# A change to a kernel

A Trainium2 kernel in raw Bass. Each change is traced through the code before it is run; then its result is given, and at the end why.

## The inputs

From the reference program:

~~~python
kernel_name = 'mk_flamingo_gated_d1_seqx_r4_b8c6f4'
~~~

The reference program's inputs, by name, type and shape:

~~~text
x: float32 [128, 128, 256]
ctx_1024: float32 [128, 128, 256]
g_xattn: float32 [1]
g_ffn: float32 [1]
L0_xattn_Wq: float32 [256, 256]
L0_xattn_bq: float32 [256]
L0_xattn_Wk: float32 [256, 256]
L0_xattn_bk: float32 [256]
L0_xattn_Wv: float32 [256, 256]
L0_xattn_bv: float32 [256]
L0_xattn_Wo: float32 [256, 256]
L0_xattn_bo: float32 [256]
L0_ffn_w_gate: float32 [1024, 256]
L0_ffn_w_up: float32 [1024, 256]
L0_ffn_w_down: float32 [256, 1024]
~~~

## The kernel

This version passes the check below. Parts that the changes do not touch are left out, as marked.

~~~python
import concourse.bass as bass
from concourse import mybir
from contextlib import ExitStack
F32 = mybir.dt.float32
F32R = mybir.dt.float32r
F16 = mybir.dt.float16
BF16 = mybir.dt.bfloat16
ALU = mybir.AluOpType
ACT = mybir.ActivationFunctionType
AX = mybir.AxisListType
P = 128
BANK = 512
HI, LO = 0, 1
# ... lines 14 to 20 left out
def flamingo_block(nc, x, ctx_in, g_x, g_f, wq, bq, wk, bk, wv, bv, wo, bo, w_gate, w_up, w_down, out):
    N_SEQ, T, D = x.shape
    INNER = w_gate.shape[0]
    HEADS, HD = 16, D // 16
    DC = D // P
    IC = INNER // P
    HPC = P // HD
    VW = 32
    HALF = INNER // 2
    PAIRS = N_SEQ // 2
    assert T == P and DC == 2 and HALF == BANK and PAIRS > 6
    SCALE = float(HD) ** -0.5
    es = ExitStack()
    with es:
        def sb(name, shape, dt=F32):
            return es.enter_context(nc.sbuf_tensor(name, shape, dt))
        def sem(name):
            return es.enter_context(nc.semaphore(name))
        psum = es.enter_context(nc.psum_tensor("psum", [P, 8 * BANK], F32))
        def bank(b, n=1):
            return psum[:, b * BANK:(b + n) * BANK]
        ident = sb("ident", [P, P])
# ... lines 43 to 48 left out
        w_t = [sb(f"w_t{n}", [P, 2, DC, D], F32R) for n in range(4)]
# ... lines 50 to 55 left out
        bq_c = sb("bq_c", [P, DC])
        bk_c = sb("bk_c", [P, DC])
        bv_c = sb("bv_c", [P, DC])
        bv_b = sb("bv_b", [P, DC, P])
        bo_b = sb("bo_b", [P, D])
        bo_eff = sb("bo_eff", [P, D])
        gates = sb("gates", [P, 2])
        tgates = sb("tgates", [P, 2])
        wabs = sb("wabs", [P, 3])
        wmean = sb("wmean", [P, 3])
        wscale = sb("wscale", [P, 3])
        cst = sb("cst", [P, 4])
# ... lines 68 to 77 stand in the diff
        k_blk = sb("k_blk", [P, 2, DC, 2, HPC, P], F32R)
        v_sb = sb("v_sb", [P, 2, HEADS, VW])
        prob = sb("prob", [P, HEADS, P])
        prob_t = sb("prob_t", [P, HEADS, P])
        o_raw = sb("o_raw", [P, 4 * P])
        o_n = sb("o_n", [P, D])
        o_t = sb("o_t", [P, 2, DC, P], F32R)
        row_max = sb("row_max", [P, HEADS])
        row_rcp = sb("row_rcp", [P, HEADS])
        x1 = sb("x1", [P, 2, D])
# ... lines 88 to 108 left out
        w_hi = sem("w_hi")
        w_lo = sem("w_lo")
# ... lines 111 to 120 left out
        with nc.Block() as block:
# ... lines 122 to 131 left out
            def _(act):
                with nc.allow_non_contiguous_dma(reason="a few hundred bias values"):
                    for dst, src in ((bq_c, bq), (bk_c, bk), (bv_c, bv)):
                        act.dma_start(dst[:, :], src.rearrange("(c p) -> p c", p=P)).then_inc(b_in, 16)
                act.dma_start(bo_b[:, :], bo.rearrange("(a d) -> a d", a=1).to_broadcast((P, D))).then_inc(b_in, 16)
                for n, g in enumerate((g_x, g_f)):
                    act.dma_start(gates[:, n:n + 1], g.rearrange("(a d) -> a d", a=1).to_broadcast((P, 1))).then_inc(b_in, 16)
                act.wait_ge(b_in, 6 * 16)
                nc.scalar.activation(tgates[:, :], gates[:, :], ACT.Tanh).then_inc(tg_done, 1)
# ... lines 141 to 148 stand in the diff
                nc.gpsimd.memset(causal[:, :], 0.0).then_inc(made, 1)
                pool.wait_ge(made, 2)
                nc.gpsimd.affine_select(out=ident[:, :], in_=ones[:, :], compare_op=ALU.is_equal, fill=0.0, base=0,
                                        pattern=[[1, P]], channel_multiplier=-1).then_inc(made, 1)
                pool.wait_ge(made, 3)
                nc.gpsimd.tensor_copy(ident16[:, :], ident[:, :])
                nc.gpsimd.tensor_copy(identb[:, :], ident[:, :])
# ... lines 156 to 165 left out
            def _(pe):
# ... lines 167 to 181 left out
                for n in range(3):
# ... lines 183 to 188 left out
                    for k in range(IC):
                        for c in range(DC):
                            if n < 2:
                                src, at = g_tern[:, n, k * D + c * P:k * D + (c + 1) * P], c * INNER + k * P
                            else:
                                src, at = g_tern[:, n, c * INNER + k * P:c * INNER + (k + 1) * P], k * D + c * P
                            last = nc.tensor.transpose(dst[:, at:at + P], src, ident16[:, :])
                    last.then_inc(g_tr, 1)
            @block.vector
            def _(dve):
                steps = [0]
                def link(ins):
                    steps[0] += 1
# ... lines 202 to 207 stand in the diff
                    nc.vector.tensor_reduce(out=wabs[:, n:n + 1], in_=g_nat[:, n, :], axis=AX.X, op=ALU.add,
                                            apply_absolute_value=True).then_inc(abs_done, 1)
# ... lines 210 to 220 stand in the diff
                nc.vector.scalar_tensor_tensor(out=bo_eff[:, :], in0=bo_b[:, :], scalar=tgates[:, 0:1],
                                               in1=bank(4)[:, 0:D], op0=ALU.mult, op1=ALU.add)
                dve.wait_ge(abs_mm, 1)
                link(nc.vector.tensor_scalar(wmean[:, :], bank(5)[:, 0:3], 1.0 / (INNER * D), QUANT_MIN, ALU.mult, ALU.max))
                link(nc.vector.reciprocal(wscale[:, :], wmean[:, :]))
                link(nc.vector.tensor_scalar(cst[:, 0:1], wmean[:, 0:1], 0.5 / QMAX, None, ALU.mult))
                link(nc.vector.tensor_scalar(cst[:, 1:2], cst[:, 0:1], wmean[:, 1:2], 1.0 / QMAX, ALU.mult, ALU.mult))
                link(nc.vector.tensor_scalar(cst[:, 2:3], wmean[:, 2:3], tgates[:, 1:2], 1.0 / QMAX, ALU.mult, ALU.mult))
                for n in range(3):
                    v = g_nat[:, n, :]
                    link(nc.vector.tensor_scalar(v, v, wscale[:, n:n + 1], 1.0, ALU.mult, ALU.min))
                    link(nc.vector.tensor_scalar(v, v, -1.0, ROUND32, ALU.max, ALU.add))
                    nc.vector.tensor_scalar(g_tern[:, n, :], v, -ROUND32, None, ALU.add).then_inc(tern, 1)
                for n, dst in enumerate((wg_t, wu_t, wd_t)):
                    dve.wait_ge(g_tr, n + 1)
                    nc.vector.tensor_copy(dst[:, :, :].rearrange("p a b -> p (a b)"),
                                          bank((6, 0, 2)[n], 2).bitcast(F16)).then_inc(g_ev, 1)
# ... lines 238 to 244 stand in the diff
        ln1_sm = sem("ln1_sm")
        ln1_rs = sem("ln1_rs")
        xn_ok = sem("xn_ok")
        xn_tr, xn_hi, xn_lo = sem("xn_tr"), sem("xn_hi"), sem("xn_lo")
        k_mm, k_hi, k_lo = sem("k_mm"), sem("k_hi"), sem("k_lo")
        q_mm, q_hi, q_lo = sem("q_mm"), sem("q_hi"), sem("q_lo")
        v_mm, v_ok = sem("v_mm"), sem("v_ok")
# ... lines 252 to 258 stand in the diff
        pv_mm = [sem("pv_mm0"), sem("pv_mm1")]
        o_ok = sem("o_ok")
        on_tr, on_rc, on_ok = sem("on_tr"), sem("on_rc"), sem("on_ok")
        ot_tr, ot_hi, ot_lo = sem("ot_tr"), sem("ot_hi"), sem("ot_lo")
        xo_mm, x1_ok = sem("xo_mm"), sem("x1_ok")
        ln2_st, ln2_ag, ln2_sm, ln2_rs, xc_ok = sem("ln2_st"), sem("ln2_ag"), sem("ln2_sm"), sem("ln2_rs"), sem("xc_ok")
        xs_1, xs_2, xs_3, xs_4 = sem("xs_1"), sem("xs_2"), sem("xs_3"), sem("xs_4")
        xq_ok, xq_tr, xqt_ok = sem("xq_ok"), sem("xq_tr"), sem("xqt_ok")
# ... lines 267 to 272 left out
        dn_mm, y_ok = sem("dn_mm"), sem("y_ok")
        S_B = [bank(0, 2), bank(2, 2)]
        GATE, UP = bank(4), bank(5)
# ... lines 276 to 282 stand in the diff
        def wait(eng, s, value):
            if not isinstance(value, int) or value > 0:
                eng.wait_ge(s, value)
        held = sem("held")
# ... lines 287 to 295 stand in the diff
                return self.even + (4 - 2 * back)
        def sections(even, first=0, last=0):
            n = even if isinstance(even, int) else None
            got = []
            for s in range(2):
                t = None if n is None else n + s
                got.append(Section(
                    even, s,
                    proj=n is None or n // 2 + 1 < PAIRS,
                    attn=t is None or 0 <= t < N_SEQ,
# ... lines 306 to 312 stand in the diff
                for c in sections(2 * i):
                    body(c)
            with eng.Fori(4, 2 * (PAIRS - 2), 2) as even:
                for c in sections(even):
                    body(c)
            for i in range(PAIRS - 2, PAIRS + 2):
                for c in sections(2 * i):
                    body(c)
        with nc.Block() as block:
# ... lines 322 to 357 stand in the diff
                    sp.wait_ge(y_st[s], 32 * PAIRS)
            @block.tensor
            def _(pe):
                def scores(c, half):
                    if half == 0:
                        pe.wait_ge(q_hi, c.even + 2)
                        pe.wait_ge(q_lo, c.even + 2)
                        pe.wait_ge(kb_ld, c.even * (8 * HPC) + 16 * HPC)
                    wait(pe, p_ok[half], c.tile(1))
                    for b in range(2):
                        dst = S_B[half][:, b * BANK:(b + 1) * BANK]
# ... lines 369 to 372 left out
                        last = nc.tensor.matmul(dst, identb[:, :], causal[:, :], start=False, stop=True)
                    last.then_inc(s_mm[half], 1)
                def probs_t(c, half):
                    pe.wait_ge(s_exp[half], c.tile(0))
                    for n in range(HPC):
                        last = nc.tensor.transpose(S_B[half][:, n * P:(n + 1) * P], prob[:, HPC * half + n, :], ident[:, :])
                    last.then_inc(p_tr[half], 1)
                def values(c, half):
# ... lines 381 to 388 stand in the diff
                        last = nc.tensor.matmul(B6[VW * j:VW * (j + 1), g * P:(g + 1) * P], v_sb[:, c.s, n, :],
                                                prob_t[:, n, :], start=True, stop=True)
                    last.then_inc(pv_mm[half], 1)
                def out_natural(c):
                    pe.wait_ge(o_ok, c.tile(1))
                    for g in range(4):
                        last = nc.tensor.transpose(B6[:, g * P:(g + 1) * P], o_raw[:, g * P:(g + 1) * P], ident[:, :])
                    last.then_inc(on_tr, 1)
                def out_t(c):
                    pe.wait_ge(on_ok, c.tile(1))
                    for ic in range(DC):
                        last = nc.tensor.transpose(OT_PS[:, ic * P:(ic + 1) * P], o_n[:, ic * P:(ic + 1) * P], ident[:, :])
                    last.then_inc(ot_tr, 1)
                def out_proj(c):
                    pe.wait_ge(ot_hi, c.tile(1))
                    pe.wait_ge(ot_lo, c.tile(1))
                    wait(pe, y_ok, c.tile(3))
                    n = 0
                    for ic in range(DC):
                        for a, w in TERMS:
                            last = nc.tensor.matmul(XO_PS, o_t[:, a, ic, :], w_t[3][:, w, ic, :],
                                                    start=n == 0, stop=n == 3 * DC - 1)
                            n += 1
                    last.then_inc(xo_mm, 1)
                def inputs_t(c):
                    if c.s == 0:
                        pe.wait_ge(c_ld, c.even * 16 + 64)
                        src, done = c_in, ctx_tr
# ... lines 417 to 447 stand in the diff
                            for a, w in TERMS:
                                last = nc.tensor.matmul(B7[:, s * D:(s + 1) * D], c_t[:, a, ic, s * P:(s + 1) * P],
                                                        w_t[2][:, w, ic, :], start=n == 0, stop=n == 3 * DC - 1)
                                n += 1
                    last.then_inc(v_mm, 2)
                def gate_up(c, half):
# ... lines 454 to 459 stand in the diff
                        for ic in range(DC):
                            last = nc.tensor.matmul(dst, xq_t[:, ic, :], w[:, ic, half * HALF:(half + 1) * HALF],
                                                    start=ic == 0, stop=ic == DC - 1)
                    last.then_inc(gu_mm[half], 1)
                def hidden_t(c):
                    pe.wait_ge(hq_ok, c.tile(3))
                    for k in range(IC):
                        last = nc.tensor.transpose(T16[:, k * P:(k + 1) * P], hq[:, k * P:(k + 1) * P], ident16[:, :])
                    last.then_inc(h_tr, 1)
                def down(c):
# ... lines 470 to 477 stand in the diff
                def quant_t(c):
                    pe.wait_ge(xq_ok, c.tile(2))
                    wait(pe, h_ok[1], c.tile(3))
                    for ic in range(DC):
                        last = nc.tensor.transpose(XQ16[:, ic * P:(ic + 1) * P], xq[:, ic * P:(ic + 1) * P], ident16[:, :])
                    last.then_inc(xq_tr, 1)
                def body(c):
                    if c.attn:
# ... lines 486 to 530 stand in the diff
                    nc.scalar.copy(prob_t[:, HPC * half:HPC * (half + 1), :].rearrange("p h k -> p (h k)"),
                                   S_B[half]).then_inc(p_ok[half], 1)
                def tanh(c, half):
# ... lines 534 to 536 left out
                    wait(act, gu_ok[half], c.tile(3))
                    nc.scalar.activation(th[:, half, :], GATE, ACT.Tanh, scale=sm[:, c.s, 4:5]).then_inc(th_ok[half], 1)
                def out_t(c):
# ... lines 540 to 565 stand in the diff
                def values(c):
                    act.wait_ge(pv_mm[1], c.tile(0))
                    wait(act, on_tr, c.tile(1))
                    nc.scalar.copy(o_raw[:, :], B6).then_inc(o_ok, 1)
                def project_v(c):
                    act.wait_ge(v_mm, c.pair(0))
                    nc.scalar.copy(v_sb[:, :, :, 0:HD].rearrange("p s h d -> p (s h) d"),
                                   B7.rearrange("p (a d) -> p a d", d=HD)).then_inc(v_ok, 2)
                def quant_t(c):
                    act.wait_ge(xq_tr, c.tile(2))
                    nc.scalar.activation(xq_t[:, :, :].rearrange("p c t -> p (c t)"), XQ16[:, 0:D], ACT.Copy,
                                         bias=-ROUND16).then_inc(xqt_ok, 1)
                def body(c):
                    if c.ffn:
                        quant_t(c)
# ... lines 581 to 623 stand in the diff
                    nc.vector.reciprocal(row_rcp[:, :], on[:, :, HD]).then_inc(on_rc, 1)
                    dve.wait_ge(on_rc, c.tile(1))
                    wait(dve, ot_tr, c.tile(2))
                    nc.vector.tensor_tensor(o_n[:, :].rearrange("p (h d) -> p h d", d=HD), on[:, :, 0:HD],
                                            row_rcp[:, :].unsqueeze(2).to_broadcast((P, HEADS, HD)), ALU.mult).then_inc(on_ok, 1)
                def gated(c, half):
                    dve.wait_ge(th_ok[half], c.tile(2))
                    wait(dve, h_ok[half], c.tile(3))
                    nc.vector.scalar_tensor_tensor(out=gu[:, half, :], in0=th[:, half, :], scalar=1.0, in1=UP,
                                                   op0=ALU.add, op1=ALU.mult).then_inc(gu_ok[half], 1)
                    dve.wait_ge(gu_ok[half], c.tile(2))
                    wait(dve, hq_ok, c.tile(3))
                    nc.vector.tensor_tensor(h[:, half, :], gu[:, half, :], GATE, ALU.mult).then_inc(h_ok[half], 1)
                def out_t(c):
# ... lines 638 to 653 stand in the diff
                    hold(dve)
                    nc.vector.bn_aggr(out=mv2[:, :], in_=st2[:, :]).then_inc(ln2_ag, 1)
                    dve.wait_ge(ln2_ag, c.tile(1))
                    wait(dve, xc_ok, c.tile(2))
                    nc.vector.tensor_scalar(ln2[:, 1:2], mv2[:, 1:2], LN_EPS, None, ALU.add)
                    nc.vector.tensor_scalar(ln2[:, 0:1], mv2[:, 0:1], -1.0, None, ALU.mult).then_inc(ln2_sm, 1)
                def row_scales(c):
# ... lines 661 to 671 left out
                    nc.vector.tensor_scalar(sm[:, t, 3:4], sm[:, t, 2:3], ln2[:, 2:3], QMAX, ALU.mult, ALU.mult).then_inc(xs_4, 1)
                def hidden_scales(c):
                    t = c.s
                    nc.vector.tensor_scalar(sm[:, t, 5:6], sm[:, t, 1:2], sm[:, t, 1:2], cst[:, 1:2], ALU.mult, ALU.mult).then_inc(hs_0, 1)
# ... lines 676 to 680 left out
                    nc.vector.tensor_scalar(sm[:, t, 7:8], sm[:, t, 6:7], sm[:, t, 5:6], QUANT_MIN, ALU.mult, ALU.max).then_inc(hs_2, 1)
                    dve.wait_ge(hs_2, c.tile(2))
                    nc.vector.reciprocal(sm[:, t, 8:9], sm[:, t, 7:8]).then_inc(hs_3, 1)
# ... lines 684 to 696 stand in the diff
                    dve.wait_ge(hs_5, c.tile(3))
                    wait(dve, y_st[t], c.even * 16 + (32 * c.s - 64))
                    nc.vector.scalar_tensor_tensor(out=y[:, t, :], in0=DOWN, scalar=sm[:, t, 10:11], in1=x1[:, t, :],
                                                   op0=ALU.mult, op1=ALU.add).then_inc(y_ok, 1)
                def first_norm(c):
                    dve.wait_ge(x_ld, c.even * 16 + 64)
                    wait(dve, xn_ok, c.pair(1))
                    for s in range(2):
                        nc.vector.bn_stats(out=st1[:, s, :], in_=x_in[:, s, :]).then_inc(ln1_st, 1)
                    dve.wait_ge(ln1_st, c.pair(0))
                    hold(dve)
                    for s in range(2):
                        nc.vector.bn_aggr(out=mv1[:, s, :], in_=st1[:, s, :]).then_inc(ln1_ag, 1)
                    dve.wait_ge(ln1_ag, c.pair(0))
                    nc.vector.tensor_scalar(ln1[:, :, 0], mv1[:, :, 0], -1.0, None, ALU.mult)
                    nc.vector.tensor_scalar(ln1[:, :, 1], mv1[:, :, 1], LN_EPS, None, ALU.add).then_inc(ln1_sm, 2)
# ... lines 713 to 750 stand in the diff
                        nc.gpsimd.tensor_tensor(ln1[:, s, 2:3], ln1[:, s, 1:2], minus_half[:, :], ALU.pow).then_inc(ln1_rs, 1)
                    pool.wait_ge(ln1_rs, c.pair(0))
                    wait(pool, xn_tr, c.pair(1))
                    hold(pool)
                    for s in range(2):
                        nc.gpsimd.tensor_scalar(xn[:, s, :], x_in[:, s, :], ln1[:, s, 0:1], ln1[:, s, 2:3],
                                                ALU.add, ALU.mult).then_inc(xn_ok, 1)
                def centre(c):
                    t = 1 - c.s
                    pool.wait_ge(ln2_sm, c.tile(1))
                    wait(pool, xs_4, c.tile(2))
# ... lines 762 to 764 left out
                def quantise(c):
                    t = 1 - c.s
                    pool.wait_ge(xs_4, c.tile(1))
                    wait(pool, xq_tr, c.tile(2))
                    hold(pool)
                    nc.gpsimd.tensor_scalar(xq[:, :], xc[:, :], sm[:, t, 3:4], ROUND16, ALU.mult, ALU.add).then_inc(xq_ok, 1)
                def quantise_hidden(c):
                    pool.wait_ge(hs_4, c.tile(2))
                    wait(pool, h_tr, c.tile(3))
                    hold(pool)
                    nc.gpsimd.tensor_scalar(hq[:, :], h[:, :, :].rearrange("p a b -> p (a b)"), sm[:, c.s, 9:10], ROUND16,
                                            ALU.mult, ALU.add).then_inc(hq_ok, 1)
                def split(whole, parts, hi_ok, lo_ok, c):
                    hi, lo = parts
# ... lines 779 to 813 stand in the diff
def kernel(**inputs):
    import numpy as np
# ... lines 816 to 827 left out
~~~

## The check

Each version is built for the chip and then run in the instruction-level simulator with its race detector on. The run must end, and the outputs must be finite and agree with the reference within bounds. A version can fail by a data race, a semaphore race, a deadlock, NaN or inf, wrong values, a read of memory that it has not written, or a refusal by the build. The simulator fills memory that was never written with NaN and refuses most reads of bytes that still belong to an earlier tile.

## Change 1, to the kernel above

~~~diff
--- before.py
+++ after.py
@@ -68,10 +68,13 @@
         x_in = sb("x_in", [P, 2, D])
         c_in = sb("c_in", [P, 2, D])
         xb = sb("xb", [P, 2, D])
+        x_res = sb("x_res", [P, 2, D])
         xn = sb("xn", [P, 2, D])
+        x_f = sb("x_f", [P, DC * 2 * P])
         xn_t = sb("xn_t", [P, 2, DC, 2 * P], F32R)
         c_f = sb("c_f", [P, DC * 2 * P])
         c_t = sb("c_t", [P, 2, DC, 2 * P], F32R)
+        q_f = sb("q_f", [P, DC * 2 * P])
         q_t = sb("q_t", [P, 2, DC, 2, P], F32R)
         k_f = sb("k_f", [P, DC * 2 * P])
         k_t = sb("k_t", [P, 2, DC, 2, P], F32R)
@@ -141,8 +144,8 @@
                 act.wait_ge(tg_done, 1)
                 for n in range(4):
                     act.wait_ge(w_tr, n + 1)
-                    nc.scalar.activation(w_t[n][:, HI].rearrange("p c o -> p (c o)"), bank(n), ACT.Copy if n < 3 else ACT.Identity,
-                                         scale=1.0 if n < 3 else tgates[:, 0:1]).then_inc(w_hi, 1)
+                    nc.scalar.activation(w_t[n][:, HI].rearrange("p c o -> p (c o)"), bank(n), ACT.Identity,
+                                         scale=(SCALE, 1.0, 1.0, tgates[:, 0:1])[n]).then_inc(w_hi, 1)
             @block.gpsimd
             def _(pool):
                 nc.gpsimd.memset(ones[:, :], 1.0).then_inc(made, 1)
@@ -202,6 +205,7 @@
                     ins.then_inc(dset, 1)
                     dve.wait_ge(dset, steps[0])
                 dve.wait_ge(b_in, 6 * 16)
+                link(nc.vector.tensor_scalar(bq_c[:, :], bq_c[:, :], SCALE, None, ALU.mult))
                 nc.vector.tensor_copy(bv_b[:, :, :], bv_c[:, :].unsqueeze(2).to_broadcast((P, DC, P))).then_inc(bvb_done, 1)
                 for n in range(3):
                     dve.wait_ge(g_in[n], 16)
@@ -210,11 +214,8 @@
                 for n in range(4):
                     dve.wait_ge(w_hi, n + 1)
                     lo, hi = (w_t[n][:, part].rearrange("p c o -> p (c o)") for part in (LO, HI))
-                    if n < 3:
-                        nc.vector.tensor_tensor(lo, bank(n), hi.bitcast(F32), ALU.subtract).then_inc(w_lo, 1)
-                    else:
-                        nc.vector.scalar_tensor_tensor(out=lo, in0=bank(n), scalar=tgates[:, 0:1], in1=hi.bitcast(F32),
-                                                       op0=ALU.mult, op1=ALU.subtract).then_inc(w_lo, 1)
+                    nc.vector.scalar_tensor_tensor(out=lo, in0=bank(n), scalar=(SCALE, 1.0, 1.0, tgates[:, 0:1])[n],
+                                                   in1=hi.bitcast(F32), op0=ALU.mult, op1=ALU.subtract).then_inc(w_lo, 1)
                 nc.vector.tensor_scalar(wo_f[:, :, :].rearrange("p c o -> p (c o)"), bank(3), tgates[:, 0:1], None,
                                         ALU.mult).then_inc(wof_done, 1)
                 dve.wait_ge(bo_mm, 1)
@@ -238,7 +239,8 @@
                 dve.wait_ge(g_ev, 3)
         x_ld, c_ld, kb_ld = sem("x_ld"), sem("c_ld"), sem("kb_ld")
         y_st = [sem("y_st0"), sem("y_st1")]
-        ctx_cp, k_cp = sem("ctx_cp"), sem("k_cp")
+        ctx_cp, k_cp, xn_cp, q_cp = sem("ctx_cp"), sem("k_cp"), sem("xn_cp"), sem("q_cp")
+        res_ok = sem("res_ok")
         ctx_tr, ctx_hi, ctx_lo = sem("ctx_tr"), sem("ctx_hi"), sem("ctx_lo")
         ln1_st = sem("ln1_st")
         ln1_ag = sem("ln1_ag")
@@ -252,7 +254,7 @@
         xb_ok = sem("xb_ok")
         s_mm = [sem("s_mm0"), sem("s_mm1")]
         s_max = [sem("s_max0"), sem("s_max1")]
-        s_sub = [sem("s_sub0"), sem("s_sub1")]
+        s_sub = sem("s_sub")
         s_exp = [sem("s_exp0"), sem("s_exp1")]
         p_tr = [sem("p_tr0"), sem("p_tr1")]
         p_ok = [sem("p_ok0"), sem("p_ok1")]
@@ -276,7 +278,7 @@
         DOWN = bank(7)[:, 0:D]
         XQ16 = bank(4).bitcast(F16)
         T16 = bank(5).bitcast(F16)
-        B6, B7 = bank(6), bank(7)
+        IN_T, B6, B7 = bank(4), bank(6), bank(7)
         OT_PS, XO_PS = bank(6)[:, 0:D], bank(7)[:, D:2 * D]
         X_V = x.rearrange("(n s) t d -> n t s d", s=2)
         C_V = ctx_in.rearrange("(n s) t d -> n t s d", s=2)
@@ -287,9 +289,9 @@
         def hold(eng):
             eng.sem_inc(held, 1)
         class Section:
-            def __init__(self, even, s, proj=True, attn=True, outp=True, ffn=True, down=True, more_ctx=True):
+            def __init__(self, even, s, proj=True, attn=True, outp=True, ffn=True, down=True, more=True):
                 self.even, self.s = even, s
-                self.proj, self.attn, self.outp, self.ffn, self.down, self.more_ctx = proj, attn, outp, ffn, down, more_ctx
+                self.proj, self.attn, self.outp, self.ffn, self.down, self.more = proj, attn, outp, ffn, down, more
             def tile(self, back):
                 return self.even + (self.s + 1 - back)
             def pair(self, back):
@@ -306,7 +308,7 @@
                     outp=t is None or 1 <= t <= N_SEQ,
                     ffn=t is None or 2 <= t < N_SEQ + 2,
                     down=t is None or 3 <= t < N_SEQ + 3,
-                    more_ctx=n is None or n // 2 + 2 < PAIRS))
+                    more=n is None or n // 2 + 2 < PAIRS))
             return got
         def walk(eng, body):
             for i in (-1, 0, 1):
@@ -322,36 +324,41 @@
             @block.sync
             def _(sp):
                 def load_x(c):
-                    wait(sp, xn_ok, c.pair(1))
-                    wait(sp, xb_ok, c.pair(1))
-                    sp.dma_start(x_in[:, :, :], X_V[pair_at(c, 1)]).then_inc(x_ld, 32)
+                    wait(sp, xn_ok, c.pair(0))
+                    hold(sp)
+                    wait(sp, xb_ok, c.pair(0))
+                    hold(sp)
+                    sp.dma_start(x_in[:, :, :], X_V[c.even // 2 + 2]).then_inc(x_ld, 32)
                 def load_ctx(c):
                     wait(sp, ctx_tr, c.pair(0))
-                    sp.dma_start(c_in[:, :, :], C_V[pair_at(c, 2)]).then_inc(c_ld, 32)
-                def pair_at(c, ahead):
-                    return c.even // 2 + ahead if isinstance(c.even, int) else c.even // 2 + ahead
+                    hold(sp)
+                    sp.dma_start(c_in[:, :, :], C_V[c.even // 2 + 2]).then_inc(c_ld, 32)
                 def spread_k(c):
                     wait(sp, k_hi, c.pair(0))
+                    hold(sp)
                     wait(sp, k_lo, c.pair(0))
+                    hold(sp)
                     wait(sp, s_mm[1], c.even + 2)
+                    hold(sp)
                     for g in range(HPC):
                         rows = slice(HD * g, HD * (g + 1))
                         sp.dma_start(k_blk[rows, :, :, :, g, :].rearrange("p a c s k -> p (a c s) k").bitcast(F32),
                                      k_t[rows, :, :, :, :].rearrange("p a c s k -> p (a c s) k").bitcast(F32)).then_inc(kb_ld, 16)
                 def store(c):
                     wait(sp, y_ok, c.tile(3))
+                    hold(sp)
                     tile = c.even + (c.s - 3)
                     sp.dma_start(out[tile], y[:, 1 - c.s, :]).then_inc(y_st[1 - c.s], 32)
                 def body(c):
-                    if c.s == 0:
-                        if c.more_ctx:
-                            load_ctx(c)
-                        if c.proj:
-                            load_x(c)
-                    elif c.proj:
+                    if c.s == 0 and c.more:
+                        load_ctx(c)
+                    if c.s == 1 and c.proj:
                         spread_k(c)
                     if c.down:
                         store(c)
+                    if c.s == 1 and c.more:
+                        load_x(c)
+                sp.dma_start(x_in[:, :, :], X_V[0]).then_inc(x_ld, 32)
                 sp.dma_start(c_in[:, :, :], C_V[0]).then_inc(c_ld, 32)
                 walk(sp, body)
                 for s in range(2):
@@ -381,8 +388,7 @@
                     if half == 0:
                         pe.wait_ge(v_ok, c.even + 2)
                         if c.proj:
-                            for read in ((ctx_cp,) if c.s == 0 else (xn_hi, xn_lo)):
-                                pe.wait_ge(read, c.pair(0))
+                            pe.wait_ge(k_cp if c.s == 0 else q_cp, c.pair(0))
                     pe.wait_ge(p_ok[half], c.tile(0))
                     for n in range(HPC * half, HPC * (half + 1)):
                         g, j = n // 4, n % 4
@@ -417,31 +423,31 @@
                     else:
                         pe.wait_ge(xn_ok, c.pair(0))
                         src, done = xn, xn_tr
-                    if c.outp:
-                        pe.wait_ge(on_ok, c.tile(1))
+                    if c.ffn:
+                        pe.wait_ge(xqt_ok, c.tile(2))
                     for ic in range(DC):
                         for s in range(2):
                             at = ic * 2 * P + s * P
-                            last = nc.tensor.transpose(B6[:, at:at + P], src[:, s, ic * P:(ic + 1) * P], ident[:, :])
+                            last = nc.tensor.transpose(IN_T[:, at:at + P], src[:, s, ic * P:(ic + 1) * P], ident[:, :])
                     last.then_inc(done, 2)
                 def project_qk(c):
                     src, n_w, done = (c_t, 1, k_mm) if c.s == 0 else (xn_t, 0, q_mm)
                     for s_ in (ctx_hi, ctx_lo) if c.s == 0 else (xn_hi, xn_lo):
                         pe.wait_ge(s_, c.pair(0))
                     if c.outp:
-                        pe.wait_ge(x1_ok, c.tile(1))
+                        pe.wait_ge(ot_lo, c.tile(1))
                     for oc in range(DC):
                         n = 0
                         for ic in range(DC):
                             for a, w in TERMS:
-                                last = nc.tensor.matmul(B7[:, oc * 2 * P:(oc + 1) * 2 * P],
+                                last = nc.tensor.matmul(B6[:, oc * 2 * P:(oc + 1) * 2 * P],
                                                         w_t[n_w][:, w, ic, oc * P:(oc + 1) * P], src[:, a, ic, :],
                                                         start=n == 0, stop=n == 3 * DC - 1)
                                 n += 1
                     last.then_inc(done, 2)
                 def project_v(c):
-                    pe.wait_ge(q_hi, c.pair(0))
-                    pe.wait_ge(q_lo, c.pair(0))
+                    if c.outp:
+                        pe.wait_ge(x1_ok, c.tile(1))
                     for s in range(2):
                         n = 0
                         for ic in range(DC):
@@ -454,6 +460,8 @@
                     if half == 0:
                         pe.wait_ge(xqt_ok, c.tile(2))
                         wait(pe, ht_ok, c.tile(3))
+                        if c.proj:
+                            pe.wait_ge(ctx_cp if c.s == 0 else xn_cp, c.pair(0))
                     else:
                         pe.wait_ge(h_ok[0], c.tile(2))
                     for dst, w in ((GATE, wg_t), (UP, wu_t)):
@@ -470,8 +478,8 @@
                     pe.wait_ge(ht_ok, c.tile(3))
                     if c.s == 0 and c.attn:
                         pe.wait_ge(v_ok, c.even + 2)
-                    elif c.s == 1 and c.proj:
-                        pe.wait_ge(k_cp, c.pair(0))
+                    elif c.s == 1:
+                        pe.wait_ge(x1_ok, c.tile(2))
                     for k in range(IC):
                         last = nc.tensor.matmul(DOWN, h_t[:, k * P:(k + 1) * P], wd_t[:, k, :], start=k == 0, stop=k == IC - 1)
                     last.then_inc(dn_mm, 1)
@@ -486,45 +494,49 @@
                         scores(c, 0)
                     if c.ffn:
                         quant_t(c)
+                    if c.outp:
+                        out_natural(c)
                     if c.down:
                         hidden_t(c)
-                    if c.outp:
-                        out_natural(c)
                     if c.attn:
                         scores(c, 1)
+                    if c.proj:
+                        inputs_t(c)
+                    if c.outp:
+                        out_t(c)
+                    if c.attn:
+                        probs_t(c, 0)
                     if c.down:
                         down(c)
-                    if c.outp:
-                        out_t(c)
                     if c.ffn:
                         gate_up(c, 0)
-                    if c.attn:
-                        probs_t(c, 0)
                     if c.outp:
                         out_proj(c)
                     if c.proj:
-                        inputs_t(c)
+                        project_qk(c)
+                    if c.ffn:
+                        gate_up(c, 1)
                     if c.attn:
                         values(c, 0)
-                    if c.ffn:
-                        gate_up(c, 1)
-                    if c.proj and c.s == 1:
-                        project_qk(c)
-                    if c.attn:
                         probs_t(c, 1)
-                    if c.proj and c.s == 0:
-                        project_qk(c)
-                    if c.attn:
-                        values(c, 1)
                     if c.proj and c.s == 1:
                         project_v(c)
+                    if c.attn:
+                        values(c, 1)
                 walk(pe, body)
             @block.scalar
             def _(act):
-                def exp(c, half):
-                    act.wait_ge(s_sub[half], c.tile(0))
-                    v = prob[:, HPC * half:HPC * (half + 1), :]
-                    nc.scalar.activation(v, v, ACT.Exp, scale=SCALE).then_inc(s_exp[half], 1)
+                def exp(c):
+                    act.wait_ge(s_sub, c.tile(0))
+                    v = prob[:, 0:HPC, :]
+                    nc.scalar.activation(v, v, ACT.Exp).then_inc(s_exp[0], 1)
+                def exp_heads(c):
+                    act.wait_ge(s_max[1], c.tile(0))
+                    wait(act, p_tr[1], c.tile(1))
+                    for n in range(HPC):
+                        last = nc.scalar.activation(prob[:, HPC + n, :], S_B[1][:, n * P:(n + 1) * P], ACT.Exp,
+                                                    bias=row_max[:, HPC + n:HPC + n + 1])
+                    last.then_inc(s_exp[1], 1)
                 def probs_out(c, half):
                     act.wait_ge(p_tr[half], c.tile(0))
                     wait(act, pv_mm[half], c.tile(1))
@@ -540,26 +552,21 @@
                     act.wait_ge(ot_tr, c.tile(1))
                     nc.scalar.copy(o_t[:, HI].rearrange("p c q -> p (c q)"), OT_PS).then_inc(ot_hi, 1)
                 def inputs_t(c):
-                    if c.s == 0:
-                        act.wait_ge(ctx_tr, c.pair(0))
-                        wait(act, ctx_lo, c.pair(1))
-                        nc.scalar.copy(c_f[:, :], B6).then_inc(ctx_cp, 2)
-                    else:
-                        act.wait_ge(xn_tr, c.pair(0))
-                        nc.scalar.copy(xn_t[:, HI].rearrange("p c q -> p (c q)"), B6).then_inc(xn_hi, 2)
+                    read, dst, free, done = (ctx_tr, c_f, ctx_lo, ctx_cp) if c.s == 0 else (xn_tr, x_f, xn_lo, xn_cp)
+                    act.wait_ge(read, c.pair(0))
+                    wait(act, free, c.pair(1))
+                    nc.scalar.copy(dst[:, :], IN_T).then_inc(done, 2)
                 def project_qk(c):
-                    if c.s == 0:
-                        act.wait_ge(k_mm, c.pair(0))
-                        wait(act, k_lo, c.pair(1))
-                    else:
-                        act.wait_ge(q_mm, c.pair(0))
+                    read, dst, bias, free, done = (k_mm, k_f, bk_c, k_lo, k_cp) if c.s == 0 else (q_mm, q_f, bq_c, q_lo, q_cp)
+                    act.wait_ge(read, c.pair(0))
+                    wait(act, free, c.pair(1))
                     for oc in range(DC):
                         cols = slice(oc * 2 * P, (oc + 1) * 2 * P)
-                        if c.s == 0:
-                            nc.scalar.activation(k_f[:, cols], B7[:, cols], ACT.Identity, bias=bk_c[:, oc:oc + 1]).then_inc(k_cp, 1)
-                        else:
-                            nc.scalar.activation(q_t[:, HI, oc].rearrange("p s t -> p (s t)"), B7[:, cols],
-                                                 ACT.Identity, bias=bq_c[:, oc:oc + 1]).then_inc(q_hi, 1)
+                        nc.scalar.activation(dst[:, cols], B6[:, cols], ACT.Identity, bias=bias[:, oc:oc + 1]).then_inc(done, 1)
+                def keep_residual(c):
+                    act.wait_ge(xb_ok, c.even + (2 if c.s == 0 else 3))
+                    wait(act, x1_ok, c.tile(1))
+                    nc.scalar.copy(x_res[:, 1 - c.s, :], xb[:, 1 - c.s, :]).then_inc(res_ok, 1)
                 def hidden_t(c):
                     act.wait_ge(h_tr, c.tile(3))
                     nc.scalar.activation(h_t[:, :], T16, ACT.Copy, bias=-ROUND16).then_inc(ht_ok, 1)
@@ -581,43 +588,44 @@
                     if c.down:
                         hidden_t(c)
                     if c.attn:
-                        exp(c, 0)
+                        exp(c)
+                    if c.proj:
+                        inputs_t(c)
                     if c.outp:
                         out_t(c)
+                    if c.attn:
+                        exp_heads(c)
                     if c.ffn:
                         tanh(c, 0)
                     if c.attn:
                         probs_out(c, 0)
                     if c.proj:
-                        inputs_t(c)
-                    if c.attn:
-                        exp(c, 1)
+                        project_qk(c)
                     if c.ffn:
                         tanh(c, 1)
-                    if c.proj and c.s == 1:
-                        project_qk(c)
                     if c.attn:
                         probs_out(c, 1)
-                    if c.proj and c.s == 0:
-                        project_qk(c)
-                    if c.attn:
-                        values(c)
+                    if (c.s == 0 and c.attn) or (c.s == 1 and c.proj):
+                        keep_residual(c)
                     if c.proj and c.s == 1:
                         project_v(c)
+                    if c.attn:
+                        values(c)
                 walk(act, body)
             @block.vector
             def _(dve):
                 def top(c, half):
                     dve.wait_ge(s_mm[half], c.tile(0))
+                    if half == 1:
+                        wait(dve, s_exp[1], c.tile(1))
                     nc.vector.tensor_reduce(out=row_max[:, HPC * half:HPC * (half + 1)],
                                             in_=S_B[half].rearrange("p (h k) -> p h k", k=P), axis=AX.X,
-                                            op=ALU.max).then_inc(s_max[half], 1)
-                def shift(c, half):
-                    dve.wait_ge(s_max[half], c.tile(0))
-                    wait(dve, p_tr[half], c.tile(1))
-                    nc.vector.tensor_tensor(prob[:, HPC * half:HPC * (half + 1), :], S_B[half].rearrange("p (h k) -> p h k", k=P),
-                                            row_max[:, HPC * half:HPC * (half + 1)].unsqueeze(2).to_broadcast((P, HPC, P)),
-                                            ALU.subtract).then_inc(s_sub[half], 1)
+                                            op=ALU.max, negate=True).then_inc(s_max[half], 1)
+                def shift(c):
+                    dve.wait_ge(s_max[0], c.tile(0))
+                    wait(dve, p_tr[0], c.tile(1))
+                    nc.vector.tensor_tensor(prob[:, 0:HPC, :], S_B[0].rearrange("p (h k) -> p h k", k=P),
+                                            row_max[:, 0:HPC].unsqueeze(2).to_broadcast((P, HPC, P)), ALU.add).then_inc(s_sub, 1)
                 def out_natural(c):
                     dve.wait_ge(on_tr, c.tile(1))
                     on = B6.rearrange("p (h w) -> p h w", w=VW)
@@ -638,16 +646,12 @@
                     dve.wait_ge(ot_hi, c.tile(1))
                     nc.vector.tensor_tensor(o_t[:, LO].rearrange("p c q -> p (c q)"), OT_PS,
                                             o_t[:, HI].rearrange("p c q -> p (c q)").bitcast(F32), ALU.subtract).then_inc(ot_lo, 1)
-                def inputs_t(c):
-                    dve.wait_ge(xn_hi, c.pair(0))
-                    nc.vector.tensor_tensor(xn_t[:, LO].rearrange("p c q -> p (c q)"), B6,
-                                            xn_t[:, HI].rearrange("p c q -> p (c q)").bitcast(F32), ALU.subtract).then_inc(xn_lo, 2)
                 def residual(c):
                     t = 1 - c.s
                     dve.wait_ge(xo_mm, c.tile(1))
-                    dve.wait_ge(xb_ok, c.tile(1))
+                    dve.wait_ge(res_ok, c.tile(1))
                     wait(dve, y_ok, c.tile(3))
-                    nc.vector.tensor_tensor(x1[:, t, :], XO_PS, xb[:, t, :], ALU.add).then_inc(x1_ok, 1)
+                    nc.vector.tensor_tensor(x1[:, t, :], XO_PS, x_res[:, t, :], ALU.add).then_inc(x1_ok, 1)
                     dve.wait_ge(x1_ok, c.tile(1))
                     nc.vector.bn_stats(out=st2[:, :], in_=x1[:, t, :]).then_inc(ln2_st, 1)
                     dve.wait_ge(ln2_st, c.tile(1))
@@ -684,13 +688,6 @@
                     dve.wait_ge(hs_3, c.tile(2))
                     nc.vector.tensor_scalar(sm[:, t, 10:11], sm[:, t, 7:8], cst[:, 2:3], None, ALU.mult).then_inc(hs_5, 1)
                     nc.vector.tensor_scalar(sm[:, t, 9:10], sm[:, t, 8:9], sm[:, t, 5:6], QMAX, ALU.mult, ALU.mult).then_inc(hs_4, 1)
-                def project_qk(c):
-                    dve.wait_ge(q_hi, c.pair(0))
-                    for oc in range(DC):
-                        nc.vector.scalar_tensor_tensor(out=q_t[:, LO, oc].rearrange("p s t -> p (s t)"),
-                                                       in0=B7[:, oc * 2 * P:(oc + 1) * 2 * P], scalar=bq_c[:, oc:oc + 1],
-                                                       in1=q_t[:, HI, oc].rearrange("p s t -> p (s t)").bitcast(F32),
-                                                       op0=ALU.add, op1=ALU.subtract).then_inc(q_lo, 1)
                 def result(c):
                     t = 1 - c.s
                     dve.wait_ge(dn_mm, c.tile(3))
@@ -713,38 +710,35 @@
                 def body(c):
                     if c.attn:
                         top(c, 0)
-                        shift(c, 0)
+                        shift(c)
                     if c.outp:
                         out_natural(c)
-                    if c.proj and c.s == 1:
-                        first_norm(c)
                     if c.attn:
                         top(c, 1)
+                    if c.outp:
+                        out_t(c)
                     if c.down:
                         result(c)
-                    if c.outp:
-                        out_t(c)
-                    if c.attn:
-                        shift(c, 1)
+                    if c.proj and c.s == 0:
+                        first_norm(c)
                     if c.ffn:
                         gated(c, 0)
                     if c.outp:
                         residual(c)
-                    if c.proj and c.s == 1:
-                        inputs_t(c)
                     if c.ffn:
                         gated(c, 1)
                     if c.outp:
                         row_scales(c)
-                    if c.proj and c.s == 1:
-                        project_qk(c)
                     if c.ffn:
                         hidden_scales(c)
                 walk(dve, body)
             @block.gpsimd
             def _(pool):
-                def add_bias(c, pair_slot):
-                    nc.gpsimd.tensor_tensor(xb[:, pair_slot, :], x_in[:, pair_slot, :], bo_eff[:, :], ALU.add).then_inc(xb_ok, 1)
+                def add_bias(c):
+                    pool.wait_ge(x_ld, c.even * 16 + 64)
+                    wait(pool, res_ok, c.even + 2)
+                    for s in range(2):
+                        nc.gpsimd.tensor_tensor(xb[:, s, :], x_in[:, s, :], bo_eff[:, :], ALU.add).then_inc(xb_ok, 1)
                 def first_norm(c):
                     pool.wait_ge(ln1_sm, c.pair(0))
                     for s in range(2):
@@ -779,35 +773,41 @@
                     nc.gpsimd.tensor_scalar(hi, whole, 1.0, 0.0, ALU.mult, ALU.add).then_inc(hi_ok, 2)
                     pool.wait_ge(hi_ok, c.pair(0))
                     nc.gpsimd.tensor_tensor(lo, whole, hi.bitcast(F32), ALU.subtract).then_inc(lo_ok, 2)
-                def split_ctx(c):
-                    pool.wait_ge(ctx_cp, c.pair(0))
-                    wait(pool, v_mm, c.pair(1))
+                def split_inputs(c):
+                    if c.s == 0:
+                        pool.wait_ge(ctx_cp, c.pair(0))
+                        wait(pool, v_mm, c.pair(1))
+                        whole, dst, hi_ok, lo_ok = c_f, c_t, ctx_hi, ctx_lo
+                    else:
+                        pool.wait_ge(xn_cp, c.pair(0))
+                        whole, dst, hi_ok, lo_ok = x_f, xn_t, xn_hi, xn_lo
                     hold(pool)
-                    split(c_f[:, :], [c_t[:, n].rearrange("p c q -> p (c q)") for n in (HI, LO)], ctx_hi, ctx_lo, c)
-                def split_k(c):
-                    pool.wait_ge(k_cp, c.pair(0))
-                    wait(pool, kb_ld, c.even * (8 * HPC) + 16 * HPC)
+                    split(whole[:, :], [dst[:, n].rearrange("p c q -> p (c q)") for n in (HI, LO)], hi_ok, lo_ok, c)
+                def split_qk(c):
+                    if c.s == 0:
+                        pool.wait_ge(k_cp, c.pair(0))
+                        wait(pool, kb_ld, c.even * (8 * HPC) + 16 * HPC)
+                        whole, dst, hi_ok, lo_ok = k_f, k_t, k_hi, k_lo
+                    else:
+                        pool.wait_ge(q_cp, c.pair(0))
+                        whole, dst, hi_ok, lo_ok = q_f, q_t, q_hi, q_lo
                     hold(pool)
-                    split(k_f[:, :], [k_t[:, n].rearrange("p c s q -> p (c s q)") for n in (HI, LO)], k_hi, k_lo, c)
+                    split(whole[:, :], [dst[:, n].rearrange("p c s q -> p (c s q)") for n in (HI, LO)], hi_ok, lo_ok, c)
                 def body(c):
+                    if c.proj:
+                        split_inputs(c)
+                    if c.proj and c.s == 0:
+                        first_norm(c)
                     if c.proj and c.s == 1:
-                        first_norm(c)
-                    if c.proj and c.s == 0:
-                        split_ctx(c)
+                        add_bias(c)
                     if c.outp:
                         centre(c)
-                    if c.s == 0 and c.attn:
-                        wait(pool, x1_ok, c.tile(1))
-                        add_bias(c, 1)
-                    if c.proj and c.s == 1:
-                        wait(pool, x1_ok, c.tile(1))
-                        add_bias(c, 0)
+                    if c.proj:
+                        split_qk(c)
                     if c.outp:
                         quantise(c)
                     if c.ffn:
                         quantise_hidden(c)
-                    if c.proj and c.s == 0:
-                        split_k(c)
                 walk(pool, body)
 _INS = ['x', 'ctx_1024', 'g_xattn', 'g_ffn', 'L0_xattn_Wq', 'L0_xattn_bq', 'L0_xattn_Wk', 'L0_xattn_bk', 'L0_xattn_Wv',
         'L0_xattn_bv', 'L0_xattn_Wo', 'L0_xattn_bo', 'L0_ffn_w_gate', 'L0_ffn_w_up', 'L0_ffn_w_down']
~~~

### Trace

1. The hunks, in order.
- Buffers: adds `x_res`, `x_f`, `q_f` (2 KiB per partition each).
- Weight setup: `SCALE` is folded into `w_t[0]`, both halves, and into `bq_c`.
- Semaphores: adds `xn_cp`, `q_cp`, `res_ok`; `s_sub` becomes single. `IN_T` is bank 4. `more_ctx` becomes `more`.
- SP: `load_x` runs a pair ahead, at s=1 after the store; holds are added.
- PE: `values` waits on `k_cp`/`q_cp`; `inputs_t` moves to bank 4, `project_qk` to bank 6; waits in `project_v`, `gate_up` and `down` change; the body is reordered, with `project_v` now before `values(c, 1)`.
- ACT: `exp_heads` reads S_B[1] directly; `inputs_t` and `project_qk` write fp32 staging; `keep_residual` is new; `project_v` now precedes `values`.
- DVE: negated maxima; one shift; `first_norm` at s=0; the residual reads `x_res`; two split helpers go.
- Pool: splits xn and q too; `add_bias` does both slots at s=1.

2. Score arithmetic. `reduce(..., negate=True)` stores -max. The half 0 `ALU.add` and the half 1 `bias=row_max[...]` both give score - max. With `w_t[0]` HI and LO both scaled and `bq_c` scaled, `ACT.Exp` needs no scale. `link` orders the scaled `bq_c` on DVE before the second block. `exp_heads` waits `s_max[1]`; `top(1)` waits `s_exp[1]` at tile(1) before rewriting `row_max`. The values agree with the old form.

3. x_in counts. Before the walk, one load gives x_ld 32. At even=-2, s=0, DVE waits -2*16+64 = 32. At s=1, `load_x` waits xn_ok 2 and xb_ok 2, then loads pair 1, for x_ld 64, which even=0 awaits. The last `more` loads pair PAIRS-1. The xn_ok wait covers both the bn_stats reads and the xn reads, since pool normalises after ln1_sm.

4. x_res. At (-2,1) `keep_residual` waits xb_ok 1, copies slot 0, res_ok 1. At (0,0) it waits xb_ok 2, copies slot 1, res_ok 2. At (0,1) `add_bias` waits res_ok 2 before overwriting xb; the copy of slot 0 waits xb_ok 3 and x1_ok 1. `residual` at (0,1) waits res_ok 1 and reads slot 0, and its x1_ok 1 releases that copy. At (2,0) the slot 1 copy waits x1_ok 2. Each write is paired with its reader.

5. Bank 4: can the context transpose meet another engine? In a section with ffn, `quant_t` waits h_ok[1] tile(3), `inputs_t` waits xqt_ok tile(2), and `gate_up(0)` waits ctx_cp or xn_cp. At (-2,1), without ffn, the previous reader is ctx_cp; PE passed `ctx_hi`/`ctx_lo` in `project_qk` at (-2,0), and pool issues those only after ctx_cp. Ordered there too.

6. Bank 6: `out_natural` waits o_ok, `out_t` waits on_ok, `project_qk` waits ot_lo, `values(c, 0)` waits k_cp or q_cp. Bank 7: `out_proj` waits y_ok tile(3); `project_v` waits x1_ok tile(1), and DVE runs `result` before `residual`. `down` at s=1 waits x1_ok tile(2); at s=0 it waits v_ok. In the tail, (N_SEQ,0) has no v_ok wait, but ht_ok follows hq_ok, then hs_4, which DVE issues after the previous `residual`. The bank accesses are ordered.

7. Staging and split buffers. x_f, q_f, k_f and c_f are each rewritten after the matching `*_lo` at pair(1). xn_t has no direct q_mm wait, but pool passed q_cp of the previous pair in `split_qk`, and ACT issues that after q_mm. q_t is rewritten after q_cp pair(0), hence after q_mm, which PE increments after both score halves of that section. The Trainium skill states that matmuls complete in program order, so the reads are done. c_t waits v_mm pair(1).

8. v_sb: can the new V land before the old V has been used? The buffer is `v_sb = sb("v_sb", [P, 2, HEADS, VW])`: slots by s, one pair, no second buffer. PE now runs, at s=1:
`if c.proj and c.s == 1: project_v(c)` and then `values(c, 1)`.
`project_v` ends with `last.then_inc(v_mm, 2)`. ACT answers with `act.wait_ge(v_mm, c.pair(0))` and copies B7 over `v_sb[:, :, :, 0:HD]`, both slots and all 16 heads. `values(c, 1)` then reads `v_sb[:, c.s, n, :]` for n = 8..15.

9. Run even=0, s=1. attn holds (tile 1), proj holds (pair 1). `values(c, 0)` waits v_ok 2, pair 0's V. `project_v` waits x1_ok 1, computes pair 1's V and raises v_mm to 4. `values(c, 1)` waits only `p_ok[half]` at tile(0) = 2; its v_ok wait sits under `half == 0`. It needs pair 0's V in slot 1. ACT's order is `probs_out(c, 1)`, which gives p_ok[1] 2, then `keep_residual`, then `project_v`, which waits v_mm 4 only.

10. Does some other wait hold ACT back until the reads finish? pv_mm[1] would show them done, but ACT waits on it in `values(c)`, now after `project_v`. `probs_out(c, 1)` waits pv_mm[1] only at tile(1), the previous tile. `keep_residual` waits xb_ok 3 and x1_ok 1, neither of which comes from `values(c, 1)`. In the other direction nothing makes PE wait for the copy, and it would then read the wrong pair. So the PE read and the ACT write of v_sb slot 1, heads 8..15, are unordered. In the old order `values(c, 1)` preceded `project_v` on PE, so v_mm itself implied the reads were complete.

11. At (-2,1) attn is false, so there is no reader. The overlap begins at (0,1) and recurs in each s=1 section with proj, including the Fori body; the last pair has no proj.

12. Is there a cycle first? At (0,1) PE's chain needs ACT `inputs_t` before `project_qk`, ACT `project_qk` before `values(c, 0)`, and DVE `gated(c, 0)` before `gate_up(c, 1)`; each is issued in compatible order. ACT `project_v` needs v_mm, which needs x1_ok from DVE `residual`, which needs xo_mm, issued earlier by PE. Pool `add_bias` needs res_ok from the preceding section. SP's `load_x` waits on `xn_ok` and `xb_ok`, and stands behind the store of its own section where there is one. No cycle was found, so execution reaches the overlap.

13. Weighing: the v_sb conflict is structural and present on every schedule, since no semaphore path joins the two accesses. With the race detector on, it should be reported before any output comparison, where the wrong pair's V or mixed V could otherwise give wrong values. The other new accesses close. The forecast is a data race on `v_sb` between the ACT copy in `project_v` and the PE matmuls of `values(c, 1)`, first at even=0, s=1.

Verdict before the run: it fails with a data race (chance of passing: 4 in 100).

### Result

The version failed with a data race.

~~~text
RaceCondition: Single-core race (core 0)
WRITE(v_sb) without proper synchronization with prior op READ(v_sb) which is PE instruction #256, but this WRITE is only synchronized with PE instructions through #255.
Prior Instruction I-648 :  PE Matmult wait:S[p_ok1]>=2 out=[dt.float32@psum_set+3328:[[4096, 32], [1, 128]]] in=[dt.float32@prob_t_set+1024:[[2048, 128], [1, 128]], dt.float32@v_sb_set+768:[[1024, 128], [1, 32]]] start_tensor_calc=True stop_tensor_calc=True tile_size=(128, 32) tile_position=(0, 0) 
Current Instruction I-1883 : ACT TensorCopy out=[dt.float32@v_sb_set:[[1024, 128], [32, 32], [1, 16]]] in=[dt.float32@psum_set+3584:[[4096, 128], [1, 512]]]  update:S[v_ok]+=2
~~~

## Trying a fix

Step 10 found this fault. PE #256 (I-648), `wait:S[p_ok1]>=2`, reads `v_sb` at 768, slot 1 head 8; ACT I-1883 overwrites it, covered only through #255. Putting `values(c, 1)` before `project_v` lets `v_mm` cover every read without another buffer or wait.

~~~diff
--- before.py
+++ after.py
@@ -520,8 +520,7 @@
                         values(c, 0)
                         probs_t(c, 1)
+                        values(c, 1)
                     if c.proj and c.s == 1:
                         project_v(c)
-                    if c.attn:
-                        values(c, 1)
                 walk(pe, body)
             @block.scalar
~~~

Each `v_mm` increment now follows both halves' reads, so ACT's copy is ordered behind them. `values(c, 1)` needs `p_ok[1]`, which ACT issues before its `project_v`, so no cycle appears. Bank 6 and bank 7 keep their waits, and the later `out_proj` follows the copy through `o_ok`. No count or buffer changes. The remaining risk is a second race, or a numeric fault in the reordered pipeline, that the early stop hid. Chance of passing: 88 in 100.

The patched version passed the check.

The pass bears the cause out: `v_mm` now follows the reads of `values(c, 1)`. That cures the race in the simulator; the patched version was not run on a chip. It gives up one part of the change, issuing `project_v` ahead of `values(c, 1)` on PE, and keeps the new ACT order. A second `v_sb` buffer per pair would be another place to mend, untested here.

## Why change 1 failed

The deciding rule, from the code and the message: a wait on a semaphore covers PE work only up to the matmul that increments it. Before the change `values(c, 1)` stood ahead of `project_v` on PE, so `v_mm` protected the reads. ACT's own `values(c)`, which waits `pv_mm[1]`, also stood ahead of its `project_v`; the change moved both, so neither wait covered the reads any more.

A chip would be at risk too: the Trainium skill's architecture overview says engines run in parallel and synchronize only through semaphores. Corruption there is possible, but no chip run was made.

The trace in hindsight. The forecast was right; steps 8 to 10 decided it, and step 9's counts hold: p_ok 2, v_ok 2, v_mm 4, x1_ok 1. One detail of step 12 is false: at (0,1) t is 1, so `ffn`, which needs t of at least 2, is off, and neither `gated` nor `gate_up` runs in that section. Its finding that execution reaches the overlap still stands. The patched version keeps the bank, staging and x_res changes of steps 3 to 7, and the check accepted them in the simulator. No second fault showed.

To carry over. When a producer is moved ahead of the last reader of a single-buffered tile, check that some wait, made directly by the overwriting engine or reached through a chain of other waits, still orders the overwrite after that reader; the producer's own increment no longer implies that the reads are finished.
